# A change to a kernel

A Trainium2 kernel in raw Bass. Each change is traced through the code before it is run; then its result is given, and at the end why.

## The inputs

From the reference program:

~~~python
kernel_name = 'mk_cond_seq_d1_seqx_r4_0dc797'
_drawn_inputs = setup_inputs
def setup_inputs(seed: int=0):
    np.random.seed(seed)
    _w = jnp.asarray
    def _rec_inputs():
        import jax
        import jax.numpy as jnp
        _rk = jax.random.key(seed)
        x = 1.648e-05 + 1 * jax.random.normal(jax.random.fold_in(_rk, 1), (32, 64, 288), jnp.float32)
        _lenS = 64 - jax.random.randint(jax.random.fold_in(_rk, 7), (32,), 0, max(1, 64 // 4) + 1, jnp.int32)
        _lenS2 = 64 - jax.random.randint(jax.random.fold_in(_rk, 8), (32,), 0, max(1, 64 // 4) + 1, jnp.int32)
        cond_1152 = 0.00914911 + 1.00357 * jax.random.normal(jax.random.fold_in(_rk, 11), (32, 288), jnp.float32)
        return (x, cond_1152)
    x, cond_1152 = _rec_inputs()
    def _L0_cond_setup():
        import jax, jax.numpy as jnp
        import numpy as np
        NUM_HEADS = 16
        NUM_EXPERTS = 4
        TOP_K = 2
        LN_EPS = 1e-06
        def _ln(h):
            mu = jnp.mean(h, axis=-1, keepdims=True)
            var = jnp.var(h, axis=-1, keepdims=True)
            return (h - mu) * jax.lax.rsqrt(var + LN_EPS)
        def _modulate(h, shift, scale):
            return h * (1.0 + scale[:, None, :]) + shift[:, None, :]
        key = jax.random.key(seed)
        ks = jax.random.split(key, 12)
        B, N, C = (8, 256, 288)
        H = 4 * C
        E = NUM_EXPERTS
        s = 0.02
        return {'x': jax.random.normal(ks[0], (B, N, C), jnp.float32), 'c': jax.random.normal(ks[1], (B, C), jnp.float32), 'w_adaln': jax.random.normal(ks[2], (C, 6 * C), jnp.float32) * s, 'b_adaln': jnp.zeros((6 * C,), jnp.float32), 'w_qkv': jax.random.normal(ks[3], (C, 3 * C), jnp.float32) * s, 'b_qkv': jnp.zeros((3 * C,), jnp.float32), 'w_proj': jax.random.normal(ks[4], (C, C), jnp.float32) * s, 'b_proj': jnp.zeros((C,), jnp.float32), 'w_gate': jax.random.normal(ks[5], (C, E), jnp.float32) * s, 'w1': jax.random.normal(ks[6], (E, C, H), jnp.float32) * s, 'b1': jnp.zeros((E, H), jnp.float32), 'w2': jax.random.normal(ks[7], (E, H, C), jnp.float32) * s, 'b2': jnp.zeros((E, C), jnp.float32)}
    _L0_cond_all = _L0_cond_setup()
    _L0_cond_in = {k: v for k, v in _L0_cond_all.items() if k in ('w_adaln', 'b_adaln', 'w_qkv', 'b_qkv', 'w_proj', 'b_proj', 'w_gate', 'w1', 'b1', 'w2', 'b2')}
    del _L0_cond_all
    return {'x': x, 'cond_1152': cond_1152, 'L0_cond_w_adaln': _L0_cond_in['w_adaln'], 'L0_cond_b_adaln': _L0_cond_in['b_adaln'], 'L0_cond_w_qkv': _L0_cond_in['w_qkv'], 'L0_cond_b_qkv': _L0_cond_in['b_qkv'], 'L0_cond_w_proj': _L0_cond_in['w_proj'], 'L0_cond_b_proj': _L0_cond_in['b_proj'], 'L0_cond_w_gate': _L0_cond_in['w_gate'], 'L0_cond_w1': _L0_cond_in['w1'], 'L0_cond_b1': _L0_cond_in['b1'], 'L0_cond_w2': _L0_cond_in['w2'], 'L0_cond_b2': _L0_cond_in['b2']}
def setup_inputs(seed=0):
    import zlib
    import numpy as np
    out = dict(_drawn_inputs(seed))
    spreads = {'L0_cond_b_adaln': (0.0, 0.425),
     'L0_cond_b_qkv': (0.0, 0.8),
     'L0_cond_b_proj': (0.0, 0.344),
     'L0_cond_b1': (0.0, 0.8),
     'L0_cond_b2': (0.0, 0.505)}
    factors = {'L0_cond_w_qkv': 7.832,
     'L0_cond_w_proj': 5.242,
     'L0_cond_w_gate': 2.843,
     'L0_cond_w1': 2.678}
    for name, (base, spread) in spreads.items():
        noise = np.random.default_rng([zlib.crc32(name.encode()), seed]).standard_normal(out[name].shape)
        drawn = base * np.exp(spread * noise) if base else spread * noise
        out[name] = jnp.asarray(drawn.astype(out[name].dtype))
    for name, factor in factors.items():
        out[name] = (out[name] * factor).astype(out[name].dtype)
    return out
~~~

## The kernel

This version passes the check below. Parts that the changes do not touch are left out, as marked.

~~~python
from contextlib import ExitStack
import concourse.bass as bass
from concourse import mybir
FP32 = mybir.dt.float32
FP32R = mybir.dt.float32r
I32 = mybir.dt.int32
BF16 = mybir.dt.bfloat16
ALU = mybir.AluOpType
ACT = mybir.ActivationFunctionType
AX = mybir.AxisListType
P = 128
PAIRS = [(0, 0), (0, 3), (3, 0), (1, 1), (1, 4), (4, 1), (2, 2)]
REST, LO = 2, 3
def adaln_moe_kernel(nc, x, cond, w_ada, b_ada, w_qkv, b_qkv, w_proj, b_proj, w_gate, w1, b1, w2, b2, out):
    B, N, C = x.shape
    E, _, H = w1.shape
    NH = 16
    HD = C // NH
    T = B * N
    NT = T // P
    TPC = 4
    NC = NT // TPC
    CT = TPC * P
    BPC = CT // N
    KF = C // P
    CR = C - KF * P
# ... lines 27 to 29 left out
    HG = NH // 4
    HW = 32
    VW = HD + 1
    HJ = H // P
    SCALE = float(HD) ** -0.5
    EPS = 1e-6
    MODN = 6 * C // 4
    IT = 2
    IR = IT * P
    ITEMS = T // IR
    TOP = 2
    MOST = TOP * ITEMS + E - 1
    ALL_ITEMS = MOST + ITEMS + 1
# ... lines 43 to 48 stand in the diff
    SH_A, SC_A, G_A, SH_M, SC_M, G_M = (k * C for k in range(6))
    x_v = x.rearrange("b n c -> (b n) c").rearrange("(i p) c -> p i c", p=P)
    out_v = out.rearrange("b n c -> (b n) c").rearrange("(i p) c -> p i c", p=P)
    SEQS = P // N
    mods_dram = nc.dram_tensor("mods_scratch", [B, 6 * C], FP32, kind="Internal").ap()
    rows_dram = nc.dram_tensor("rows_scratch", [E * REGION, XW], FP32, kind="Internal").ap()
    res_dram = nc.dram_tensor("results_scratch", [TOP * T + IR, C], FP32, kind="Internal").ap()
    res_v = res_dram[0:TOP * T, :].rearrange("(s i p) c -> p s i c", p=P, s=TOP)
    mods_v = mods_dram.rearrange("(i s) c -> s i c", s=SEQS)
    ctx = ExitStack()
    with ctx:
        def sb(name, shape, dt=FP32, scope=ctx):
            return scope.enter_context(nc.sbuf_tensor(name, shape, dt))
        def sem(name):
            return ctx.enter_context(nc.semaphore(name))
        ps = ctx.enter_context(nc.psum_tensor("ps", [P, 8, 512], FP32))
        x_sb = sb("x_sb", [P, NT, C])
        s_att = ExitStack()
        kblk = sb("kblk", [P, HG, BPC, 4, N], BF16, s_att)
        pT = sb("pT", [P, 4, HG, N], FP32, s_att)
# ... lines 69 to 73 left out
        w2_raw = sb("w2_raw", [P, HJ, C])
# ... lines 75 to 87 left out
        w2s = [sb("w2s_0", [P, 2, HJ, C], FP32R)]
# ... lines 89 to 92 left out
        before = sb("before", [P, P])
# ... lines 94 to 121 left out
        item_row = sb("item_row", [P, ALL_ITEMS], I32)
        sa = ExitStack()
        wqk = sb("wqk", [P, 5, 2 * NH, HW], FP32R, sa)
        wv = sb("wv", [P, 5, C], FP32R, sa)
        wp = sb("wp", [P, 5, C], FP32R, sa)
        wg = sb("wg", [P, KT, E], FP32, sa)
        bqk = sb("bqk", [P, 2, HG], FP32, sa)
        bv_b = sb("bv_b", [P, C], FP32, sa)
        bp_b = sb("bp_b", [P, C], FP32, sa)
        stats = sb("stats", [P, NT, 6], FP32, sa)
        mv = sb("mv", [P, NT, 2], FP32, sa)
        rstd = sb("rstd", [P, NT], FP32, sa)
        mv2 = sb("mv2", [P, 2, 2], FP32, sa)
        stats2 = sb("stats2", [P, 2, 6], FP32, sa)
        rstd2 = sb("rstd2", [P, 2], FP32, sa)
        mods1 = sb("mods1", [P, TPC, 2, C], FP32, sa)
        mods2 = sb("mods2", [P, TPC, 3, C], FP32, sa)
        y1 = sb("y1", [P, TPC, CX], FP32, sa)
# ... lines 140 to 148 stand in the diff
        assert 9 * C + KT * B <= TPC * 3 * C
        mods2_flat = mods2[:].rearrange("p i k c -> p (i k c)")
        mod_sb = mods2_flat[0:B, 0:6 * C]
        c_sb = mods2_flat[0:B, 6 * C:9 * C].rearrange("b (k c) -> b k c", c=C)
        sT = mods2_flat[:, 9 * C:9 * C + KT * B].rearrange("p (k b) -> p k b", b=B)
        kTb = sb("kTb", [P, HG, CT], BF16, sa)
        sa.close()
        w1s.append(sb("w1s_1", [P, 5, HJ, P], FP32R))
        w2s.append(sb("w2s_1", [P, 2, HJ, C], FP32R))
        xr = sb("xr", [P, IT, XW])
        xT = sb("xT", [P, 5, IR], FP32R)
        h32 = sb("h32", [P, 2, IR])
        hs = sb("hs", [P, 2, HJ, IR], FP32R)
# ... lines 162 to 169 left out
        ld_c, ld_ada, ld_x, ld_qkv, ld_wp = map(sem, ("ld_c", "ld_ada", "ld_x", "ld_qkv", "ld_wp"))
        ld_bqk, ld_small, ld_b1, ld_w1, ld_w2 = map(sem, ("ld_bqk", "ld_small", "ld_b1", "ld_w1", "ld_w2"))
        ld_mods1, ld_mods2, ld_b2, mods_out, stored = map(
            sem, ("ld_mods1", "ld_mods2", "ld_b2", "mods_out", "stored"))
        ld_rows, pads_out, scattered = sem("ld_rows"), sem("pads_out"), sem("scattered")
        rows_out, rows_sent, results_sent = sem("rows_out"), sem("rows_sent"), sem("results_sent")
        ld_res = [sem(f"ld_res{k}") for k in range(SLOTS)]
        ld_low, low_gated, low_added = sem("ld_low"), sem("low_gated"), sem("low_added")
        ld_gm, ld_x0 = sem("ld_gm"), sem("ld_x0")
        router_chain = sem("router_chain")
        pool_chain, ident_ready, bias_set, consts_ready, pads_ready = map(
            sem, ("pool_chain", "ident_ready", "bias_set", "consts_ready", "pads_ready"))
        wqk_ready, wv_ready, wp_ready, bqk_ready = map(sem, ("wqk_ready", "wv_ready", "wp_ready", "bqk_ready"))
        e_ready, s_ready, sT_done, sT_ready, mod_done, mod_ready = map(
            sem, ("e_ready", "s_ready", "sT_done", "sT_ready", "mod_done", "mod_ready"))
        var1_ready, rstd1_ready = sem("var1_ready"), sem("rstd1_ready")
        dve_chain, passed = sem("dve_chain"), sem("passed")
        y1_norm, y1_ready, t1_done, h1_hi, h1_ready = map(sem, ("y1_norm", "y1_ready", "t1_done", "h1_hi", "h1_ready"))
        qk_done, qk_read, kTb_ready, kblk_zero, kblk_ready, v_done, v_ready = map(sem, ("qk_done", "qk_read", "kTb_ready", "kblk_zero", "kblk_ready", "v_done", "v_ready"))
        mx_done, red_done, mt_done, add_done, st_done = map(
            sem, ("mx_done", "red_done", "mt_done", "add_done", "st_done"))
        exp_done, pv_done, o_ready = map(sem, ("exp_done", "pv_done", "o_ready"))
        ot_done, ox_hi, ox_ready, pj_done, pj_read, x2_ready = map(
            sem, ("ot_done", "ox_hi", "ox_ready", "pj_done", "pj_read", "x2_ready"))
        var2_ready, rstd2_ready, y2_norm, y2_ready, t2_done, yT_ready = map(
            sem, ("var2_ready", "rstd2_ready", "y2_norm", "y2_ready", "t2_done", "yT_ready"))
        lg_done, lg_ready, rmax_ready, rexp_ready, sel_ready, rt_done, rt_read, route_ready, items_ready = map(
            sem, ("lg_done", "lg_ready", "rmax_ready", "rexp_ready", "sel_ready", "rt_done", "rt_read",
                  "route_ready", "items_ready"))
        w1hi, w1_ready, w1_rest, w2hi, w2_ready, t_done, xT_hi, xT_ready, next_kept = map(
            sem, ("w1hi", "w1_ready", "w1_rest", "w2hi", "w2_ready", "t_done", "xT_hi", "xT_ready", "next_kept"))
        h_hi, w_kept = sem("h_hi"), sem("w_kept")
        s1_done, gelu_done, h_ready, s2_done, y_read, y_ready, res_ready = map(
            sem, ("s1_done", "gelu_done", "h_ready", "s2_done", "y_read", "y_ready", "res_ready"))
        block = ctx.enter_context(nc.Block())
        def upto(n):
            return n + 1
# ... lines 207 to 252 left out
        def unit_slot(j):
            half = j % 2
            return ps[:, j // 2 % 4, IR * half:IR * (half + 1)]
        def over_items(eng, e, item, *between):
            eng.wait_ge(items_ready, 1)
            items = eng.value_load(per_expert[0:1, 0, bass.ds(e, 1)], min_val=0, max_val=ITEMS)
            first = eng.value_load(per_expert[0:1, 1, bass.ds(e, 1)], min_val=0, max_val=MOST)
            for k, work in enumerate(between):
                with eng.If(items > k):
                    item(first + k)
                work(first)
            with eng.Fori(len(between), ITEMS) as k:
                with eng.If(k < items):
                    item(first + k)
        @block.sync
        def _(sp):
# ... lines 269 to 273 left out
            sp.dma_start(w_ada_sb[CR:CR + 1, KF, :], b_ada.unsqueeze(0)).then_inc(ld_ada, 16)
            for c in range(1, NC):
                sp.dma_start(x_sb[:, TPC * c:TPC * (c + 1), :],
                             x_v[:, TPC * c:TPC * (c + 1), :]).then_inc(ld_x, 16)
            def send_modulation(half):
                sp.wait_ge(mod_ready, half + 1)
                cols = slice(2 * MODN * half, 2 * MODN * (half + 1))
                sp.dma_start(mods_dram[:, cols], mod_sb[:, cols]).then_inc(mods_out, 16)
                sp.wait_ge(mods_out, 16 * (half + 1))
            def spread(dst, c, first, n, s):
                for q in range(SEQS):
                    sp.dma_start(dst[N * q:N * (q + 1)],
                                 mods_v[q, bass.ds(TPC * c, TPC), first:first + n * C].rearrange(
                                     "i (k c) -> i k c", c=C).partition_broadcast(N)).then_inc(s, 16)
# ... lines 288 to 290 left out
            with sp.Fori(0, NC - 1) as c:
# ... lines 292 to 298 left out
            spread(mods2, NC - 1, G_A, 3, ld_mods2)
            sp.wait_ge(mx_done, upto(NT))
            load_split(sp, w1_raw, w1[0], ld_w1)
            sp.wait_ge(pv_done, upto(NT))
            sp.dma_start(w2_raw[:], w2[0].rearrange("(p j) c -> p j c", j=HJ)).then_inc(ld_w2, 16)
# ... lines 304 to 320 stand in the diff
                wait_apart(sp, t_done, upto(IT * n + IT))
                wait_apart(sp, next_kept, upto(n + 1))
                load_rows(n + 1)
            def load_next(e):
# ... lines 325 to 331 stand in the diff
            with sp.Fori(0, E - 2) as e:
                over_items(sp, e, item, lambda first: None, lambda first: None, lambda first: load_next(e + 1))
            def load_gates(first):
                for q in range(SEQS):
                    sp.dma_start(gm[N * q:N * (q + 1), :, :],
                                 mods_v[q, :, G_M:G_M + C].partition_broadcast(N)).then_inc(ld_gm, 16)
# ... lines 338 to 344 stand in the diff
            over_items(sp, E - 1, item, load_low)
            before_last = sp.value_load(per_expert[0:1, 1, E - 1:E], min_val=0, max_val=MOST)
            items = sp.value_load(per_expert[0:1, 0, E - 1:E], min_val=0, max_val=ITEMS)
            sp.wait_ge(results_sent, upto(items + before_last))
# ... lines 349 to 360 left out
        def _(pool):
            nc.gpsimd.memset(ident[:], 0.0).then_inc(pool_chain, 1)
            pool.wait_ge(pool_chain, 1)
            nc.gpsimd.affine_select(out=ident[:], in_=ident[:], compare_op=ALU.not_equal, fill=1.0, base=0,
                                    pattern=[[-1, P]], channel_multiplier=1).then_inc(ident_ready, 1)
            nc.gpsimd.memset(bqk[:, 0, :], 0.0).then_inc(bias_set, 1)
            nc.gpsimd.memset(bqk[:, 1, :], 1.0).then_inc(bias_set, 1)
# ... lines 368 to 374 stand in the diff
            pool.wait_ge(pool_chain, 3)
            start_counts(pool, rows_sent, results_sent)
            nc.gpsimd.affine_select(out=tri[:], in_=tri[:], compare_op=ALU.is_gt, fill=0.0, base=0,
                                    pattern=[[1, E], [-1, E]], channel_multiplier=0).then_inc(consts_ready, 1)
            nc.gpsimd.memset(ones[:], 1.0).then_inc(consts_ready, 1)
            nc.gpsimd.memset(before[:], 1.0).then_inc(router_chain, 1)
            nc.gpsimd.memset(pad_rows[:], 0.0).then_inc(router_chain, 1)
            pool.wait_ge(router_chain, 2)
            nc.gpsimd.affine_select(out=before[:], in_=before[:], compare_op=ALU.is_gt, fill=0.0, base=0,
                                    pattern=[[1, P]], channel_multiplier=-1).then_inc(consts_ready, 1)
            nc.gpsimd.iota(pad_rows[:, :, CX + E:XW].bitcast(I32), pattern=[[1, IT], [0, E]], base=TOP * T,
                           channel_multiplier=IT).then_inc(consts_ready, 1)
            nc.gpsimd.iota(token_i[:], pattern=[[P, NT]], base=0, channel_multiplier=1).then_inc(consts_ready, 1)
            nc.gpsimd.iota(first_i[:], pattern=[[REGION, E], [IR, ITEMS]], base=0,
                           channel_multiplier=0).then_inc(consts_ready, 1)
            nc.gpsimd.iota(number_i[:], pattern=[[1, ALL_ITEMS]], base=0, channel_multiplier=0).then_inc(consts_ready, 1)
            def rstd1(tiles, n, links):
                pool.wait_ge(var1_ready, n)
                nc.gpsimd.tensor_scalar(rstd[:, tiles], mv[:, tiles, 1], EPS, None, ALU.add).then_inc(pool_chain, 1)
# ... lines 394 to 396 left out
            def modulate1(c, links):
                pool.wait_ge(ld_mods1, 16 * SEQS * c + 16 * SEQS)
                for i in range(TPC):
                    y = y1[:, i, 0:C]
                    pool.wait_ge(y1_norm, upto(TPC * c + i + 1))
                    nc.gpsimd.tensor_tensor(y, y, mods1[:, i, 1, :], ALU.mult).then_inc(pool_chain, 1)
                    pool.wait_ge(pool_chain, links + 2 * i + 1)
                    nc.gpsimd.tensor_tensor(y1[:, i, C:CX].rearrange("p (r n) -> p r n", n=CR),
                                            rep_last(y, REP - 1), rep_last(mods1[:, i, 0, :], REP - 1),
                                            ALU.add).then_inc(pool_chain, 1)
                    pool.wait_ge(pool_chain, links + 2 * i + 2)
                    nc.gpsimd.tensor_tensor(y, y, mods1[:, i, 0, :], ALU.add).then_inc(y1_ready, 1)
            def tile_norm(t, c, links):
                wait_apart(pool, var2_ready, upto(TPC * c + t + 1))
                nc.gpsimd.tensor_scalar(rstd2[:, t % 2:t % 2 + 1], mv2[:, t % 2, 1:2], EPS, None,
                                        ALU.add).then_inc(pool_chain, 1)
# ... lines 413 to 417 left out
                nc.gpsimd.tensor_tensor(y, y, mods2[:, t, 2, :], ALU.mult).then_inc(pool_chain, 1)
                pool.wait_ge(pool_chain, links + 1)
                nc.gpsimd.tensor_tensor(y2[:, t, C:CX].rearrange("p (r n) -> p r n", n=CR),
                                        rep_last(y, REP - 1), rep_last(mods2[:, t, 1, :], REP - 1),
                                        ALU.add).then_inc(pool_chain, 1)
                pool.wait_ge(pool_chain, links + 2)
                nc.gpsimd.tensor_tensor(y, y, mods2[:, t, 1, :], ALU.add).then_inc(y2_ready, 1)
            def chunk(c, more):
                links = BEFORE + LINKS * c
                pool.wait_ge(ld_mods2, 16 * SEQS * c + 16 * SEQS)
# ... lines 428 to 437 left out
                pool.sem_inc(rows_sent, 1)
            def send_rows(h, c):
                wait_apart(pool, route_ready, upto(2 * c + h + 1))
                for i in (2 * h, 2 * h + 1):
                    for choice in range(TOP):
                        nc.gpsimd.indirect_dma_start(
                            rows_dram, bass.IndirectOffsetOnAxis(ap=places[:, choice, i, 0:1], axis=0), y2[:, i, :],
# ... lines 445 to 447 left out
            rstd1(slice(0, TPC), 1, 4)
# ... lines 449 to 452 left out
            rstd1(slice(TPC, NT), 2, BEFORE)
            with pool.Fori(0, NC - 1) as c:
                chunk(c, True)
            chunk(NC - 1, False)
            def item(n):
                wait_apart(pool, y_ready, upto(n + 1))
                for i in range(IT):
                    nc.gpsimd.indirect_dma_start(
                        res_dram, bass.IndirectOffsetOnAxis(ap=item_to[:, i:i + 1], axis=0), y_out[:, i, :],
# ... lines 462 to 465 left out
            def expert(e, q):
                def rest_lo(first):
                    wait_apart(pool, w1hi, upto(KT * e + 2 * KT))
                    for r in (1, 3):
                        rr = slice(CR * r, CR * (r + 1))
                        nc.gpsimd.tensor_tensor(w1s[1 - q][rr, REST], w1_in[rr, KF], w1s[1 - q][rr, REST],
                                                ALU.subtract).then_inc(w1_rest, 1)
# ... lines 473 to 479 stand in the diff
                if c == 0:
                    pool.wait_ge(ld_low, 16)
                    pool.wait_ge(ld_gm, 16 * SEQS)
                tiles = slice(TPC * c, TPC * (c + 1))
                nc.gpsimd.tensor_tensor(res_low[:, tiles], res_low[:, tiles], gm[:, tiles], ALU.mult).then_inc(low_gated, 1)
                pool.wait_ge(low_gated, c + 1)
                nc.gpsimd.tensor_tensor(x_sb[:, tiles], x_sb[:, tiles], res_low[:, tiles], ALU.add).then_inc(low_added, 1)
# ... lines 487 to 490 left out
            over_items(pool, E - 1, item, *[lambda first, c=c: add_low(c) for c in range(NC)])
        @block.scalar
        def _(act):
# ... lines 494 to 496 left out
            act.dma_start(bv_b[:], b_qkv[2 * C:3 * C].partition_broadcast(P)).then_inc(ld_small, 16)
            act.dma_start(bp_b[:], b_proj.partition_broadcast(P)).then_inc(ld_small, 16)
            act.wait_ge(bias_set, 2)
            for qk in range(2):
                for i in range(4):
                    act.dma_start(bqk[HW * i:HW * i + HD, qk, :],
                                  b_qkv[qk * C:(qk + 1) * C].rearrange("(g i d) -> i d g", i=4, d=HD)[i],
# ... lines 504 to 569 left out
            def w2_hi(e, q):
                wait_apart(act, ld_w2, 16 * e + 16)
                nc.scalar.activation(w2s[q][:, 0], w2_raw[:], ACT.Copy).then_inc(w2hi, 1)
            def prepare(n):
                for i in range(IT):
                    wait_apart(act, t_done, upto(IT * n + i + 1))
                    copy(xT[:, 0:KT, P * i:P * (i + 1)],
                         ps[:, 6 + i, 0:KT * P].rearrange("p (k t) -> p k t", t=P)).then_inc(xT_hi, 1)
            def expert(e, q):
                def item(n):
# ... lines 580 to 586 left out
                def next_w1(first):
                    with act.If(e < E - 1):
                        wait_apart(act, s2_done, upto(IT * first))
                        w1_hi(e + 1, 1 - q)
                def next_w2(first):
                    with act.If(e < E - 1):
                        w2_hi(e + 1, 1 - q)
# ... lines 594 to 598 left out
            act.wait_ge(rows_sent, upto(NC))
# ... lines 600 to 604 left out
        def _(dve):
# ... lines 606 to 611 left out
            def split_weight(dst, raw, s):
                for k in range(KT):
                    last = V.tensor_copy(dst(k), raw(k))
# ... lines 615 to 617 left out
                for r in (1, 3):
                    rr = slice(CR * r, CR * (r + 1))
                    last = V.tensor_tensor(dst(REST)[rr], raw(KF)[rr], dst(REST)[rr], ALU.subtract)
                last.then_inc(s, 1)
# ... lines 622 to 625 left out
            V.tensor_tensor(c_sb[:, 2, :], c_sb[:, 2, :], c_sb[:, 0, :], ALU.mult).then_inc(s_ready, 1)
            dve.wait_ge(sT_done, 1)
            V.tensor_copy(sT[:, 0:KF, :], ps[:, 0, 0:KF * B].rearrange("p (k b) -> p k b", b=B))
            V.tensor_copy(sT[0:CR, KF, :], ps[0:CR, 0, KF * B:KT * B]).then_inc(sT_ready, 1)
            def stats1(tiles):
                for t in tiles:
                    last = V.bn_stats(stats[:, t, :], x_sb[:, t, :])
                link(last)
                for t in tiles:
                    last = V.bn_aggr(mv[:, t, :], stats[:, t, :])
                last.then_inc(var1_ready, 1)
            def modulation(half):
                dve.wait_ge(mod_done, half + 1)
                cols = slice(2 * MODN * half, 2 * MODN * (half + 1))
                link(V.tensor_copy(mod_sb[:, cols].rearrange("b (g n) -> b g n", n=MODN),
                                   ps[0:B, 4 + 2 * half:6 + 2 * half, 0:MODN]))
                scale = mod_sb[:, (SC_A, SC_M)[half]:(SC_A, SC_M)[half] + C]
                V.tensor_scalar(scale, scale, 1.0, None, ALU.add).then_inc(mod_ready, 1)
# ... lines 644 to 647 left out
            qk_raw = wqkv_raw[:, :, 0:2 * C].rearrange("p k (h d) -> p k h d", d=HD)
            split_weight(lambda s: wqk[:, s, :, 0:HD], lambda k: qk_raw[:, k], wqk_ready)
# ... lines 650 to 652 left out
            V.tensor_scalar(bqk[:, 0, :], bqk[:, 0, :], SCALE, None, ALU.mult).then_inc(bqk_ready, 1)
            def rest_of_start():
                dve.wait_ge(ld_wp, SPLIT_LD)
                split_weight(lambda s: wp[:, s, :], lambda k: wp_raw[:, k, :], wp_ready)
                modulation(1)
                dve.wait_ge(ld_x, 16 * (NC - 1))
# ... lines 659 to 664 stand in the diff
                         h_ready, xT_ready, next_kept, y_read, y_ready, w1_ready, w1_rest, w2_ready)
            V.tensor_copy(token[:], token_i[:])
            V.tensor_copy(i_number[:], number_i[:])
            link(V.tensor_copy(i_first[:], first_i[:]))
            link(V.tensor_copy(count[:], i_first[:, :, 0]))
            def x_tile(c, i):
                return x_sb[:, bass.ds(TPC * c + i, 1), :].rearrange("p a c -> p (a c)")
            def norm1(c):
                dve.wait_ge(t1_done, upto(TPC * c))
                for i in range(TPC):
                    V.tensor_scalar(y1[:, i, 0:C], x_tile(c, i),
                                    mv[:, bass.ds(TPC * c + i, 1), 0:1].rearrange("p a b -> p (a b)"),
                                    rstd[:, bass.ds(TPC * c + i, 1)], ALU.subtract, ALU.mult).then_inc(y1_norm, 1)
            def lo_of_tile(dst, src):
                V.tensor_tensor(dst[:, LO:LO + KF], src[:, 0:KF], dst[:, 0:KF], ALU.subtract)
                lo = slice(2 * CR, P)
                return V.tensor_tensor(dst[lo, REST], src[lo, KF], dst[lo, REST], ALU.subtract)
            def neg_max(t, c):
                dve.wait_ge(mx_done, upto(TPC * c + t + 1))
                dve.wait_ge(mt_done, upto(TPC * c + t))
                V.tensor_reduce(mpad[:].rearrange("p g (i w) -> p g i w", w=HW)[:, :, :, HD],
                                ps[:, 0:2, :].rearrange("p b (g i k) -> p (b g) i k", i=4, k=N),
                                AX.X, ALU.max, negate=True).then_inc(red_done, 1)
            def add_max(t, c):
                dve.wait_ge(mt_done, upto(TPC * c + t + 1))
                q = qT[:, :, P * (t % TPC):P * (t % TPC + 1)]
# ... lines 691 to 707 stand in the diff
            def norm2(i, c):
                wait_apart(dve, rstd2_ready, upto(TPC * c + i + 1))
                dve.wait_ge(rows_sent, upto(c))
                V.tensor_scalar(y2[:, i, 0:C], x_tile(c, i), mv2[:, i % 2, 0:1], rstd2[:, i % 2:i % 2 + 1],
                                ALU.subtract, ALU.mult).then_inc(y2_norm, 1)
            def job(name, c, bank, base):
                kind, i = name
                n = upto(TPC * c + i + 1)
                if kind == "T1":
                    dve.wait_ge(h1_hi, n)
                    lo_of_tile(h1[:, :, P * i:P * (i + 1)],
                               ps[:, bank, 0:KT * P].rearrange("p (k t) -> p k t", t=P)).then_inc(h1_ready, 1)
                elif kind == "QK":
                    if i == 0:
                        dve.wait_ge(mx_done, upto(TPC * c))
                    dve.wait_ge(kTb_ready, upto(HG * c + i + 1))
                    for h in range(4):
                        rows = slice(HW * h, HW * (h + 1))
                        last = V.tensor_copy(kblk[rows, i, :, h, :], kTb[rows, i].rearrange("p (b n) -> p b n", n=N))
# ... lines 727 to 734 stand in the diff
                               ).then_inc(ox_ready, 1)
                elif kind == "PJ":
                    dve.wait_ge(pj_done, n)
                    V.tensor_tensor(pj[:, i % 2, :], ps[:, bank, 0:C], bp_b[:], ALU.add).then_inc(pj_read, 1)
                    dve.wait_ge(ld_mods2, 16 * SEQS * c + 16 * SEQS)
                    dve.wait_ge(pj_read, n)
                    link(V.tensor_tensor(pj[:, i % 2, :], pj[:, i % 2, :], mods2[:, i, 0, :], ALU.mult), base)
                    V.tensor_tensor(x_tile(c, i), x_tile(c, i), pj[:, i % 2, :], ALU.add).then_inc(x2_ready, 1)
# ... lines 743 to 746 left out
                elif kind == "LG":
                    dve.wait_ge(lg_done, n)
                    V.tensor_copy(logits[:, i, :], ps[:, bank, 0:E]).then_inc(lg_ready, 1)
                elif kind == "RT":
                    route(i, c, bank, base)
            def select(h, c, base):
                n = upto(2 * c + h + 1)
                own = logits[:, 2 * h:2 * h + 2, :]
                l_j = own.unsqueeze(2).broadcast_to([P, 2, E, E])
                l_e = own.unsqueeze(3).broadcast_to([P, 2, E, E])
# ... lines 757 to 761 left out
                V.tensor_tensor(r_exp[:], own, r_max[:].unsqueeze(2).broadcast_to([P, 2, E]),
                                ALU.subtract).then_inc(rmax_ready, 1)
                eq16 = r_eq[:].rearrange("p t e j -> p t (e j)")
                tri16 = tri[:].rearrange("p e j -> p (e j)").unsqueeze(1).broadcast_to([P, 2, E * E])
# ... lines 766 to 769 left out
            def route(h, c, bank, base):
# ... lines 771 to 777 left out
                V.tensor_tensor(count[:], count[:], ps[:, bank, 2 * E:3 * E], ALU.add).then_inc(rt_read, 1)
# ... lines 779 to 790 left out
                V.scalar_tensor_tensor(y2[:, 2 * h:2 * h + 2, CX + E:XW].bitcast(I32), r_pos[:], float(T),
                                       token[:, bass.ds(TPC * c + 2 * h, 2)].unsqueeze(2).broadcast_to([P, 2, E]),
                                       ALU.mult, ALU.add).then_inc(route_ready, 1)
# ... lines 794 to 828 left out
            with dve.Fori(0, NC - 1) as c:
                chunk(c, True, LINKS * c)
                assert chain[0] - before == LINKS, chain[0] - before
            chain[0] = before + LINKS * (NC - 1)
            chunk(NC - 1, False, 0)
            link(V.tensor_tensor(i_in[:], i_first[:], count[:].unsqueeze(2).broadcast_to([P, E, ITEMS]), ALU.is_lt))
            link(V.tensor_reduce(i_n[:], i_in[:], AX.X, ALU.add))
            V.tensor_scalar(i_skip[:], i_n[:], -float(IR), float(REGION), ALU.mult, ALU.add)
            link(V.tensor_tensor(i_tri[:], tri[:], i_n[:].unsqueeze(1).broadcast_to([P, E, E]), ALU.mult))
            link(V.tensor_reduce(i_before[:], i_tri[:], AX.X, ALU.add))
            link(V.tensor_tensor(i_from[:], i_number[:].unsqueeze(2).broadcast_to([P, ALL_ITEMS, E - 1]),
                                 i_before[:, 1:E].unsqueeze(1).broadcast_to([P, ALL_ITEMS, E - 1]), ALU.is_ge))
            link(V.tensor_tensor(i_from[:], i_from[:], i_skip[:, 0:E - 1].unsqueeze(1).broadcast_to(
                [P, ALL_ITEMS, E - 1]), ALU.mult))
            link(V.tensor_reduce(i_row[:], i_from[:], AX.X, ALU.add))
            V.scalar_tensor_tensor(item_row[:], i_number[:], float(IR), i_row[:], ALU.mult, ALU.add)
            V.tensor_copy(per_expert[:, 0], i_n[:])
            V.tensor_copy(per_expert[:, 1], i_before[:])
# ... lines 847 to 852 stand in the diff
                    last = V.tensor_tensor(w1s[q][:, LO + k], w1_in[:, k], w1s[q][:, k], ALU.subtract)
                last.then_inc(w1_ready, 1)
            def prepare(n):
                for i in range(IT):
                    dve.wait_ge(xT_hi, upto(IT * n + i + 1))
                    lo_of_tile(xT[:, :, P * i:P * (i + 1)],
                               ps[:, 6 + i, 0:KT * P].rearrange("p (k t) -> p k t", t=P)).then_inc(xT_ready, 1)
            def keep_next(n):
                wait_apart(dve, ld_rows, 16 * n + 16)
                V.tensor_copy(next_w[:], xr[:, :, CX:XW]).then_inc(next_kept, 1)
            def expert(e, q):
                def item(n):
                    dve.wait_ge(s2_done, upto(IT * n))
                    for j in range(HJ):
# ... lines 867 to 869 left out
                        V.tensor_tensor(hs[:, 1, j, :], h32[:, j % 2, :], hs[:, 0, j, :],
                                        ALU.subtract).then_inc(h_ready, 1)
                    wait_apart(dve, results_sent, upto(n))
                    wait_apart(dve, next_kept, upto(n + 1))
                    V.tensor_copy(item_w[:], next_w[:, :, bass.ds(e, 1)].rearrange("p i a -> p (i a)"))
                    V.tensor_copy(item_to[:], next_w[:, :, bass.ds(E + e, 1)].rearrange(
# ... lines 876 to 879 left out
                    for i in range(IT):
                        dve.wait_ge(s2_done, upto(IT * n + i + 1))
                        V.tensor_tensor(y_add[:, i, :], ps[:, 4 + i, 0:C],
                                        b2_b[:, bass.ds(e, 1), :].rearrange("p a c -> p (a c)"), ALU.add
                                        ).then_inc(y_read, 1)
                    wait_apart(dve, y_read, upto(IT * n + IT))
                    for i in range(IT):
                        ins = V.tensor_scalar(y_out[:, i, :], y_add[:, i, :], item_w[:, i:i + 1], None, ALU.mult)
                    ins.then_inc(y_ready, 1)
# ... lines 889 to 895 stand in the diff
            for r in (1, 3):
# ... lines 897 to 903 stand in the diff
            dve.wait_ge(ld_b2, 16 * E)
            with dve.Fori(0, E // 2) as e:
                expert(2 * e, 0)
                expert(2 * e + 1, 1)
            dve.wait_ge(low_added, NC)
            for k in range(NT // FT):
                tiles = slice(FT * k, FT * (k + 1))
                dve.wait_ge(ld_res[k % SLOTS], 16 * (k // SLOTS + 1))
                link(V.tensor_tensor(res[:, k % SLOTS], res[:, k % SLOTS], gm[:, tiles], ALU.mult))
                V.tensor_tensor(x_sb[:, tiles, :], x_sb[:, tiles, :], res[:, k % SLOTS], ALU.add).then_inc(res_ready, 1)
        @block.tensor
        def _(pe):
            M = nc.tensor.matmul
            def split_matmul(out_ap, stat, mov):
                for n, (a, b) in enumerate(PAIRS):
                    last = M(out_ap, stat(a), mov(b), start=(n == 0), stop=(n == len(PAIRS) - 1))
                return last
            pe.wait_ge(ident_ready, 2)
            pe.wait_ge(s_ready, 1)
            for k in range(KT):
                n = P if k < KF else CR
                last = nc.tensor.transpose(ps[0:n, 0, B * k:B * (k + 1)], c_sb[:, 2, P * k:P * k + n], ident[0:B, 0:B])
            last.then_inc(sT_done, 1)
            pe.wait_ge(sT_ready, 1)
            pe.wait_ge(ld_ada, 3 * 16)
            for g in range(4):
                cols = slice(MODN * g, MODN * (g + 1))
                o = ps[0:B, 4 + g, 0:MODN]
                for k in range(KT):
                    n = P if k < KF else CR + 1
                    last = M(o, sT[0:n, k, :], w_ada_sb[0:n, k, cols], start=(k == 0), stop=(k == KF))
                if g % 2 == 1:
                    last.then_inc(mod_done, 1)
            def transpose_tile(rows, bank):
                for k in range(KT):
                    last = nc.tensor.transpose(ps[:, bank, P * k:P * (k + 1)], rows[:, P * k:P * (k + 1)], ident[:])
# ... lines 940 to 946 left out
            def job(name, c, bank):
# ... lines 948 to 962 left out
                elif kind == "OT":
                    pe.wait_ge(o_ready, n)
                    transpose_tile(o_sb[:, i % 2, :], bank).then_inc(ot_done, 1)
# ... lines 966 to 972 left out
                elif kind == "LG":
                    pe.wait_ge(yT_ready, n)
                    for k in range(KT):
                        rows = slice(0, P if k < KF else CR)
                        last = M(ps[:, bank, 0:E], yT[rows, i % 2, k, :], wg[rows, k, :],
                                 start=(k == 0), stop=(k == KF))
                    last.then_inc(lg_done, 1)
                elif kind == "RT":
# ... lines 981 to 986 left out
                    M(o[2], ones[:], r_sel[:, 1], start=False, stop=True).then_inc(rt_done, 1)
            def max_scores(t, c):
# ... lines 989 to 992 left out
                for g in range(HG):
                    for q in range(SEQS):
                        first = P * (t % TPC) + N * q
                        last = M(ps[N * q:N * (q + 1), g // 2, 4 * N * (g % 2):4 * N * (g % 2 + 1)],
                                 qTb[:, g, first:first + N],
                                 kblk[:, g, SEQS * (t % TPC) + q].rearrange("p i n -> p (i n)"), start=True, stop=True)
                last.then_inc(mx_done, 1)
            def move_max(t, c):
                pe.wait_ge(red_done, upto(TPC * c + t + 1))
                for g in range(HG):
                    last = nc.tensor.transpose(ps[:, 0, P * g:P * (g + 1)], mpad[:, g, :], ident[:])
                last.then_inc(mt_done, 1)
            def scores(t, c):
                pe.wait_ge(add_done, upto(TPC * c + t + 1))
                pe.wait_ge(o_ready, upto(TPC * c + t))
                for q in range(SEQS):
                    toks = slice(P * t + N * q, P * t + N * (q + 1))
                    for g in range(HG):
                        for i in range(4):
                            rows = slice(HW * i, HW * (i + 1))
                            last = M(ps[N * q:N * (q + 1), 4 + i, N * g:N * (g + 1)], kT[rows, g, toks],
                                     qT[rows, g, toks], start=True, stop=True)
                last.then_inc(st_done, 1)
            def weigh_values(t, c, half):
                if half == 0:
# ... lines 1018 to 1027 stand in the diff
                pe.wait_ge(qk_read, upto(2 * HG * c + 2 * HG))
                pe.wait_ge(v_ready, upto(TPC * c + 1))
                pe.wait_ge(yT_ready, upto(TPC * c))
                pe.wait_ge(lg_ready, upto(TPC * c))
# ... lines 1032 to 1063 left out
            with pe.Fori(0, NC - 1) as c:
                chunk(c, True)
            chunk(NC - 1, False)
            def prepare(n):
                wait_apart(pe, ld_rows, 16 * n + 16)
                pe.wait_ge(xT_ready, upto(IT * n))
                for i in range(IT):
                    transpose_tile(xr[:, i, :], 6 + i).then_inc(t_done, 1)
            def expert(e, q):
                def item(n):
                    pe.wait_ge(xT_ready, upto(IT * n + IT))
                    for j in range(HJ):
                        pe.wait_ge(gelu_done, upto(HJ * n + max(j // 2 * 2 - 6, 0)))
# ... lines 1077 to 1082 stand in the diff
                        for j in range(HJ):
                            if i == 0:
                                pe.wait_ge(h_ready, upto(HJ * n + j + 1))
                            for k, (a, b) in enumerate(((0, 0), (0, 1), (1, 0))):
                                last = M(ps[:, 4 + i, 0:C], hs[:, a, j, rows], w2s[q][:, b, j, :],
                                         start=(j == 0 and k == 0), stop=(j == HJ - 1 and k == 2))
# ... lines 1089 to 1095 stand in the diff
            with pe.Fori(0, E // 2) as e:
                expert(2 * e, 0)
                expert(2 * e + 1, 1)
_INS = ["x", "cond_1152", "L0_cond_w_adaln", "L0_cond_b_adaln", "L0_cond_w_qkv", "L0_cond_b_qkv", "L0_cond_w_proj",
# ... lines 1100 to 1115 left out
~~~

## The check

Each version is built for the chip and then run in the instruction-level simulator with its race detector on. The run must end, and the outputs must be finite and agree with the reference within bounds. A version can fail by a data race, a semaphore race, a deadlock, NaN or inf, wrong values, a read of memory that it has not written, or a refusal by the build. The simulator fills memory that was never written with NaN and refuses most reads of bytes that still belong to an earlier tile. The race detector takes semaphore waits and drains, with what follows from them, as order. Queue order serves between TensorE's matmuls and transposes, except in the row-tile case below; on another engine it does not order a compute instruction's write after an earlier compute instruction's read, whatever the distance. It also counts as data races, when nothing orders them, two engines on one PSUM bank and 32-partition quadrant, reads included; two matmuls from different row tiles of one tiling mode into one bank and quadrant; and two Pool instructions in which different Q7 cores both read or both write the same 16 partitions, the cores being counted from each operand's start partition. A wait on an engine's compute instruction covers its earlier compute instructions. Most reads of SBUF or PSUM bytes last written under another tensor's name are refused, padding included.

## Change 1, to the kernel above

~~~diff
--- before.py
+++ after.py
@@ -43,6 +43,7 @@
     REGION = T + 2 * IR
     XW = CX + 2 * E
     FT = 2
+    POOL_J = 3
     SLOTS = 4
     FAR = 2.0 ** 15
     assert E * REGION < FAR
@@ -140,9 +141,9 @@
         y2 = sb("y2", [P, TPC, XW], FP32, sa)
         yT = sb("yT", [P, 2, KT, P], FP32, sa)
         h1 = sb("h1", [P, 5, CT], FP32R, sa)
-        va = sb("va", [P, TPC, NH, VW], FP32, sa)
+        va = sb("va", [P, TPC, NH, SEQS, VW], FP32, sa)
         mpad = sb("mpad", [P, HG, P], FP32, sa)
-        rden = sb("rden", [P, NH], FP32, sa)
+        rden = sb("rden", [N, 2, NH // 2, SEQS], FP32, sa)
         o_sb = sb("o_sb", [P, 2, CX], FP32, sa)
         ox = sb("ox", [P, 2, 5, P], FP32R, sa)
         pj = sb("pj", [P, 2, C], FP32, sa)
@@ -304,17 +305,20 @@
             sp.wait_ge(items_ready, 1)
             end = [sp.value_load(per_expert[0:1, 2, e:e + 1], min_val=REGION * e, max_val=REGION * e + T)
                    for e in range(E)]
+            def load_rows(n):
+                row = sp.value_load(item_row[0:1, bass.ds(n, 1)], min_val=0, max_val=E * REGION - IR)
+                sp.dma_start(xr[:], rows_dram[bass.ds(row, IR), :].rearrange("(i p) c -> p i c", p=P)
+                             ).then_inc(ld_rows, 16)
+            sp.wait_ge(rows_sent, upto(NC))
+            with sp.If(end[0] >= IR):
+                load_rows(0)
             for e in range(E):
                 for n in range(2 if e == E - 1 else 1):
                     sp.dma_start(rows_dram[bass.ds(end[e] + IR * n, IR), :].rearrange("(p j) c -> p j c", j=IT),
                                  pad_rows[:]).then_inc(pads_out, 16)
-            sp.wait_ge(rows_sent, upto(NC))
             sp.wait_ge(pads_out, 16 * (E + 1))
-            def load_rows(n):
-                row = sp.value_load(item_row[0:1, bass.ds(n, 1)], min_val=0, max_val=E * REGION - IR)
-                sp.dma_start(xr[:], rows_dram[bass.ds(row, IR), :].rearrange("(i p) c -> p i c", p=P)
-                             ).then_inc(ld_rows, 16)
-            load_rows(0)
+            with sp.If(end[0] < IR):
+                load_rows(0)
             for e in range(E):
                 sp.dma_start(b2_b[:, e, :], b2[e, :].partition_broadcast(P)).then_inc(ld_b2, 16)
             def item(n):
@@ -325,7 +329,7 @@
                 sp.wait_ge(w1_ready, upto(e + 1))
                 sp.wait_ge(w1_rest, upto(2 * e + 2))
                 load_split(sp, w1_raw, w1[bass.ds(e + 1, 1), :, :].rearrange("a c h -> (a c) h"), ld_w1)
-                sp.wait_ge(w2_ready, upto(e + 1))
+                sp.wait_ge(w2_ready, upto(2 * e + 2))
                 sp.dma_start(w2_raw[:, :, :],
                              w2[bass.ds(e + 1, 1), :, :].rearrange("a (p j) c -> (a p) j c", j=HJ)).then_inc(ld_w2, 16)
             load_next(0)
@@ -338,7 +342,7 @@
             def load_low(first):
                 sp.wait_ge(w1_ready, upto(E))
                 sp.wait_ge(w1_rest, upto(2 * E))
-                sp.wait_ge(w2_ready, upto(E))
+                sp.wait_ge(w2_ready, upto(2 * E))
                 sp.wait_ge(results_sent, upto(first))
                 sp.dma_start(res_low[:], res_v[:, 0]).then_inc(ld_low, 16)
             over_items(sp, E - 2, item, load_gates)
@@ -368,7 +372,7 @@
             nc.gpsimd.memset(wqk[:, 0:3].bitcast(FP32), 0.0).then_inc(pads_ready, 1)
             nc.gpsimd.memset(wqk[:, 3:5].bitcast(FP32), 0.0).then_inc(pads_ready, 1)
             nc.gpsimd.memset(minus_half[:], -0.5).then_inc(pool_chain, 1)
-            nc.gpsimd.memset(va[:], 1.0).then_inc(consts_ready, 1)
+            nc.gpsimd.memset(va[:], 0.0).then_inc(consts_ready, 1)
             nc.gpsimd.memset(mpad[:], 0.0).then_inc(consts_ready, 1)
             start_counts(pool, y1_ready, y2_ready, rstd2_ready)
             nc.gpsimd.memset(tri[:], 1.0).then_inc(pool_chain, 1)
@@ -473,7 +477,7 @@
                     wait_apart(pool, w1_rest, upto(2 * e + 4))
                 def w2_lo(first):
                     wait_apart(pool, w2hi, upto(e + 2))
-                    nc.gpsimd.tensor_tensor(w2s[1 - q][:, 1], w2_raw[:], w2s[1 - q][:, 0],
+                    nc.gpsimd.tensor_tensor(w2s[1 - q][:, 1, :POOL_J], w2_raw[:, :POOL_J], w2s[1 - q][:, 0, :POOL_J],
                                             ALU.subtract).then_inc(w2_ready, 1)
                 over_items(pool, e, item, rest_lo, w2_lo)
             def add_low(c):
@@ -659,6 +663,8 @@
                 stats1(range(TPC, NT))
                 dve.wait_ge(ld_small, 4 * 16)
             dve.wait_ge(consts_ready, 9)
+            for q in range(SEQS):
+                V.memset(va[N * q:N * (q + 1), :, :, q, HD], 1.0)
             dve.wait_ge(rstd1_ready, 1)
             start_counts(dve, kblk_ready, y1_norm, h1_ready, v_ready, red_done, add_done, o_ready, ox_ready, pj_read,
                          x2_ready, var2_ready, y2_norm, lg_ready, rmax_ready, sel_ready, rt_read, route_ready,
@@ -691,17 +697,14 @@
                 V.tensor_tensor(q, q, ps[:, 0, :].rearrange("p (g q) -> p g q", q=P), ALU.add).then_inc(add_done, 1)
             def normalise(t, c, base):
                 dve.wait_ge(pv_done, upto(TPC * c + t + 1))
+                o_ps = ps[0:N, 4:6, 0:NH // 2 * SEQS * VW].rearrange("p b (h q d) -> p b h q d", q=SEQS, d=VW)
+                o_heads = o_sb[:, t % 2, 0:C].rearrange("p (b h d) -> p b h d", b=2, d=HD)
                 for q in range(SEQS):
-                    rows = slice(N * q, N * (q + 1))
-                    o_ps = ps[rows, 4 + q, 0:NH * VW].rearrange("p (h d) -> p h d", d=VW)
-                    last = V.reciprocal(rden[rows, :], o_ps[:, :, HD])
+                    last = V.reciprocal(rden[:, :, :, q], o_ps[:, :, :, q, HD])
                 link(last, base)
                 for q in range(SEQS):
-                    rows = slice(N * q, N * (q + 1))
-                    o_ps = ps[rows, 4 + q, 0:NH * VW].rearrange("p (h d) -> p h d", d=VW)
-                    last = V.tensor_tensor(o_sb[rows, t % 2, 0:C].rearrange("p (h d) -> p h d", d=HD),
-                                           o_ps[:, :, 0:HD], rden[rows, :].unsqueeze(2).broadcast_to([N, NH, HD]),
-                                           ALU.mult)
+                    last = V.tensor_tensor(o_heads[N * q:N * (q + 1)], o_ps[:, :, :, q, 0:HD],
+                                           rden[:, :, :, q].unsqueeze(3).broadcast_to([N, 2, NH // 2, HD]), ALU.mult)
                 link(last, base)
                 V.tensor_copy(o_sb[:, t % 2, C:CX].rearrange("p (r n) -> p r n", n=CR),
                               rep_last(o_sb[:, t % 2, :], REP - 1)).then_inc(o_ready, 1)
@@ -727,8 +730,12 @@
                     last.then_inc(kblk_ready, 1)
                 elif kind == "V":
                     dve.wait_ge(v_done, n)
-                    V.tensor_tensor(va[:, i, :, 0:HD], ps[:, bank, 0:C].rearrange("p (h d) -> p h d", d=HD),
-                                    bv_b[:].rearrange("p (h d) -> p h d", d=HD), ALU.add).then_inc(v_ready, 1)
+                    for q in range(SEQS):
+                        rows = slice(N * q, N * (q + 1))
+                        last = V.tensor_tensor(va[rows, i, :, q, 0:HD],
+                                               ps[rows, bank, 0:C].rearrange("p (h d) -> p h d", d=HD),
+                                               bv_b[rows].rearrange("p (h d) -> p h d", d=HD), ALU.add)
+                    last.then_inc(v_ready, 1)
                 elif kind == "OT":
                     dve.wait_ge(ox_hi, n)
                     lo_of_tile(ox[:, i % 2], ps[:, bank, 0:KT * P].rearrange("p (k t) -> p k t", t=P)
@@ -847,6 +854,10 @@
             link(V.tensor_copy(per_expert[:, 2], count[:]))
             dve.sem_inc(items_ready, 1)
             w1_in = w1_raw[:].rearrange("p k (q j) -> p k j q", j=HJ)
+            def w2_lo(e, q):
+                dve.wait_ge(w2hi, upto(e + 1))
+                V.tensor_tensor(w2s[q][:, 1, POOL_J:], w2_raw[:, POOL_J:], w2s[q][:, 0, POOL_J:],
+                                ALU.subtract).then_inc(w2_ready, 1)
             def w1_lo(e, q):
                 dve.wait_ge(w1hi, upto(KT * e + KF))
                 for k in range(KF):
@@ -889,7 +900,10 @@
                 def next_w1(first):
                     with dve.If(e < E - 1):
                         w1_lo(e + 1, 1 - q)
-                over_items(dve, e, item, next_w1)
+                def next_w2(first):
+                    with dve.If(e < E - 1):
+                        w2_lo(e + 1, 1 - q)
+                over_items(dve, e, item, next_w1, next_w2)
             start_counts(dve, h_hi, w_kept)
             w1_lo(0, 0)
             dve.wait_ge(w1hi, upto(KT))
@@ -897,7 +911,9 @@
                 rr = slice(CR * r, CR * (r + 1))
                 V.tensor_tensor(w1s[0][rr, REST], w1_in[rr, KF], w1s[0][rr, REST], ALU.subtract).then_inc(w1_rest, 1)
             dve.wait_ge(w2hi, upto(1))
-            V.tensor_tensor(w2s[0][:, 1], w2_raw[:], w2s[0][:, 0], ALU.subtract).then_inc(w2_ready, 1)
+            V.tensor_tensor(w2s[0][:, 1, :POOL_J], w2_raw[:, :POOL_J], w2s[0][:, 0, :POOL_J],
+                            ALU.subtract).then_inc(w2_ready, 1)
+            w2_lo(0, 0)
             dve.wait_ge(rows_sent, upto(NC))
             keep_next(0)
             prepare(0)
@@ -1018,10 +1034,10 @@
                     pe.wait_ge(v_ready, upto(TPC * c + t + 1))
                     wait_apart(pe, exp_done, upto(TPC * c + t + 1))
                 for h in range(NH // 2 * half, NH // 2 * (half + 1)):
-                    for q in range(SEQS):
-                        rows = slice(N * q, N * (q + 1))
-                        last = M(ps[rows, 4 + q, VW * h:VW * (h + 1)], pT[rows, h % 4, h // 4, :],
-                                 va[rows, t, h, :], start=True, stop=True)
+                    width = SEQS * VW
+                    first = width * (h % (NH // 2))
+                    last = M(ps[0:N, 4 + half, first:first + width], pT[:, h % 4, h // 4, :],
+                             va[:, t, h].rearrange("p q d -> p (q d)"), start=True, stop=True)
                 if half == 1:
                     last.then_inc(pv_done, 1)
             def chunk(c, more):
@@ -1077,6 +1093,7 @@
                         split_matmul(unit_slot(j), lambda a: w1s[q][:, a, j, :],
                                      lambda b: xT[:, b, :]).then_inc(s1_done, 1)
                     prepare(n + 1)
+                    pe.wait_ge(w2_ready, upto(2 * e + 2))
                     pe.wait_ge(y_read, upto(IT * n))
                     for i in range(IT):
                         rows = slice(P * i, P * (i + 1))
@@ -1089,7 +1106,6 @@
                         last.then_inc(s2_done, 1)
                 pe.wait_ge(w1_ready, upto(e + 1))
                 pe.wait_ge(w1_rest, upto(2 * e + 2))
-                pe.wait_ge(w2_ready, upto(e + 1))
                 over_items(pe, e, item)
             pe.wait_ge(items_ready, 1)
             prepare(0)
~~~

### Trace

1. Hunks in order.
 - Constants: `POOL_J = 3`.
 - SBUF: `va` becomes [128,4,16,2,19], `rden` becomes [64,2,8,2].
 - SP start: `load_rows(0)` moves ahead of the pad DMAs when `end[0] >= IR`, otherwise stays after them; rows_dram, xr, `ld_rows`, `pads_out`.
 - SP `load_next` and `load_low`: `w2_ready` thresholds doubled.
 - Pool: `va` memset to 0; `w2_lo` covers only j<3.
 - DVE start: ones written into `va[..., q, HD]`.
 - `normalise`: reads `ps[0:64, 4:6]`, both sequences.
 - `V` job: one write per sequence.
 - DVE `w2_lo` for j>=3, `next_w2`, and the start-up split.
 - PE: one K=128 matmul per head; the `w2_ready` wait moves into `item`.

2. Sizes. N=64, C=288, NH=16, HD=18, VW=19, SEQS=2, TPC=4, NC=4, E=4, HJ=9, IR=256, REGION=2560. `va` goes from 4864 to 9728 bytes per partition and `rden` from 64 to 128, so `sa` grows by 4928. The tensors made after `sa.close()` share that space; w1s_1, w2s_1, xr, xT, h32 and hs already take 72512 bytes, and lines 162 to 169 add more. With the scopes of lines 69 to 121 left out no total can be formed.

3. Does the growth move an overlap into danger? Before `va`, the `sa` tensors keep their places (about 84 KB), so the overlays of w1s_1, w2s_1, xr and hs see the same tensors as before. What shifts is `mpad` to `kTb`, under tensors of lines 162 to 169. Those are used with the items, after `rows_sent`; `o_sb`, `ox` and `pj` feed x, then routing, then `rows_sent`, so their last accesses come earlier. Nothing printed breaks this.

4. Who writes all of `va`? Pool memsets 0 with an increment of `consts_ready`. Its increments are va, mpad, tri, ones, before, pad_rows, token_i, first_i and number_i: nine. DVE waits `consts_ready, 9`, then writes 1.0 at column HD for q=0 on partitions 0-63 and q=1 on 64-127. The `V` job writes only columns 0:HD of each sequence's own block. The cross blocks stay 0, since no other printed line writes `va`. PE waits `v_ready` of tile t, incremented by the second of the two `V` writes, and that wait covers the first write and the earlier memsets. Closed.

5. Values of the matmul. `scores` puts keys on partitions (kT is stationary) and queries on columns, at `N*q` for sequence q. So pT is [128 keys, 64 queries] per head, and pT.T @ va gives [64, 2*19]; block q sums only over keys of sequence q, because the other rows are 0. Column 18 gives the denominator. Head h lands in bank 4+h//8 at 38*(h%8): head 0 at 0, head 7 ends at 304, head 8 in bank 5 at 0. 304 fits the 512 columns. Each group is one matmul with `start=True`; by the Trainium skill's PSUM page this clears bits, not data, over the bank, so earlier heads' results stay. pT comes from exp and is finite, so the zero products are 0. Closed.

6. PSUM order. Half 0 writes bank 4 after `exp_done` of tile t. If exp is announced once per tile, as the threshold TPC*c+t+1 says, bank 5 is free too. `normalise` waits `pv_done`, incremented at half 1, and PE matmuls complete in program order. The next `scores` waits `o_ready`, incremented after `normalise`'s reads and links. The matmul now spans all 128 rows, so two row tiles no longer arise in PV. Closed.

7. `normalise` operands. The reciprocals read [64,2,8] from `ps[0:64]` into `rden[:, :, :, q]`. Each product has out [64,2,8,18], one PSUM input and one SBUF input, with three free dims as `select` uses. Output for q=1 starts at partition 64 while the inputs start at 0. Is that a hang? The VectorE page's hang needs two SBUF tensor inputs in different quadrants; here there is one, and a changed output quadrant only holds the instruction. Heads split as `(b h d)`, matching bank and h%8. Two `link` calls remain, so the LINKS assert holds. The link after the products also orders the next tile's `rden` writes after these reads.

8. Early `load_rows(0)`. Can it read rows not yet written, or race with the pads? With end[0]>=256, expert 0 has at least one item and item 0 starts at row 0, so rows 0-255 are real and scattered before `rows_sent`. Pads for expert 0 start at end[0]>=256; the other regions start at 2560 or later. Disjoint. With end[0]<256 the load follows the `pads_out` wait. Exactly one branch runs, so `ld_rows` gets 16 once. Later loads follow the pads wait. `item_row` is covered by `items_ready`. Closed.

9. `w2_ready` counts. DVE's start count makes 1. Start-up adds two: 3 = upto(2). Each next expert adds one from Pool and one from DVE: 5, 7, 9 = upto(8) = upto(2*E). Could a later increment stand in for a missing one? Expert e+1's increments need `w2hi` of e+1, which needs `ld_w2`, and SP issues that load only after `w2_ready` reaches upto(2*e+2), both increments of e. So each threshold is the full set up to e; which engine finishes last does not matter. The DMA into w2_raw follows both readers, and ACT's read through `w2hi`. Closed.

10. DVE writing `w2s[1-q][:, 1, 3:]` against PE's reads for expert e-1: ACT's `next_w1` waits `s2_done, upto(IT*first)` and ACT's `next_w2` is expected after it; DVE's `w2_lo` waits `w2hi`. Pool writes j<3, DVE j>=3, disjoint. PE waits `w2_ready` inside `item`, before the first read of w2s; an expert with no items reads none. Two DVE inputs both start at partition 0. Closed.

11. Deadlock through DVE's new wait. In expert e DVE stops after item first+1 until `w2hi` of e+1. Its load was issued by SP in expert e-1 (or by `load_next(0)`), after `w2_ready` for e, which DVE gave in expert e-1. ACT must reach `w2_hi(e+1)` without DVE's item first+2. ACT's `over_items` call is among lines left out (594 to 598). If its slots are `next_w1, next_w2`, as defined, ACT arrives after item first+1, which DVE has served. A later slot would make ACT need DVE's `h32` releases and hang; no printed line shows that. PE's wait at e=0 is met by DVE before `prepare(0)`. No cycle in print.

12. Weighing. No fault found in the printed code. Riskiest new access: the K=128 read of `va`, closed by the memset to 0 with `consts_ready, 9` and by `v_ready`. The residual risks are ACT's hidden slot order and the unsummed space. Forecast: it should pass.

Verdict before the run: it passes the check (chance of passing: 80 in 100).

### Result

The version passed the check.

## Why change 1 passed

A near version failed with a data race:

~~~text
RaceCondition: Serialization hazard (Pool instruction with Q7 core 0 writing SBUF partitions 64-79 then Pool instruction with Q7 core 4 writing SBUF partitions 64-79): the earlier instruction is Pool instruction #15 and engine Pool is only synchronized with Pool instructions through #13 when the current instruction issues; two Q7 cores both reading, or both writing, the same 16 SBUF partitions at the same time can corrupt data and hang the Pool engine (seen on trn2 hardware). Make the Pool engine wait for the earlier instruction's completion before it issues the current one.
Earlier instruction:
[cut]
~~~

From that version to this one:

~~~diff
--- before.py
+++ after.py
@@ -178,5 +178,5 @@
         ld_low, low_gated, low_added = sem("ld_low"), sem("low_gated"), sem("low_added")
         ld_gm, ld_x0 = sem("ld_gm"), sem("ld_x0")
-        router_chain, va_zero = sem("router_chain"), sem("va_zero")
+        router_chain = sem("router_chain")
         pool_chain, ident_ready, bias_set, consts_ready, pads_ready = map(
             sem, ("pool_chain", "ident_ready", "bias_set", "consts_ready", "pads_ready"))
@@ -373,8 +373,5 @@
             nc.gpsimd.memset(wqk[:, 3:5].bitcast(FP32), 0.0).then_inc(pads_ready, 1)
             nc.gpsimd.memset(minus_half[:], -0.5).then_inc(pool_chain, 1)
-            nc.gpsimd.memset(va[:], 0.0).then_inc(va_zero, 1)
-            pool.wait_ge(va_zero, 1)
-            for q in range(SEQS):
-                nc.gpsimd.memset(va[N * q:N * (q + 1), :, :, q, HD], 1.0).then_inc(consts_ready, 1)
+            nc.gpsimd.memset(va[:], 0.0).then_inc(consts_ready, 1)
             nc.gpsimd.memset(mpad[:], 0.0).then_inc(consts_ready, 1)
             start_counts(pool, y1_ready, y2_ready, rstd2_ready)
@@ -666,5 +663,7 @@
                 stats1(range(TPC, NT))
                 dve.wait_ge(ld_small, 4 * 16)
-            dve.wait_ge(consts_ready, 10)
+            dve.wait_ge(consts_ready, 9)
+            for q in range(SEQS):
+                V.memset(va[N * q:N * (q + 1), :, :, q, HD], 1.0)
             dve.wait_ge(rstd1_ready, 1)
             start_counts(dve, kblk_ready, y1_norm, h1_ready, v_ready, red_done, add_done, o_ready, ox_ready, pj_read,
~~~

The easiest place to break was the preparation of `va`, which needs zeros everywhere and a 1.0 at column HD of each sequence's own half. The passing version keeps one Pool write, `nc.gpsimd.memset(va[:], 0.0)`, starting at partition 0. DVE does the half-partition writes, `V.memset(va[N * q:N * (q + 1), :, :, q, HD], 1.0)`, after `dve.wait_ge(consts_ready, 9)`. Nine increments arrive (va, mpad, tri, ones, before, pad_rows, token_i, first_i, number_i), so the zeros precede the ones. PE reads after `v_ready`, from later DVE writes.

The near version wrote the ones on Pool. With q=1 the operand starts at partition 64, so Q7 core 0 writes 64-79. The next compute instruction, `nc.gpsimd.memset(mpad[:], 0.0)`, starts at 0, so core 4 writes 64-79. The message says Pool was synchronized only through #13; #15 and its successor are likely the q=1 memset and the `mpad` memset, with #13 likely the zero fill that `va_zero` waits on. The tensors differ, but the deciding rule, from the message and the check, concerns partitions: two unordered Pool instructions in which different cores write the same 16. In the passing version the `va` and `mpad` memsets both start at 0 over all partitions, so each core keeps its own.

On a chip. No chip run of this version is shown, and a pass in the simulator leaves that open.

The trace in hindsight. Step 4 decided it: nine `consts_ready` increments, then the DVE ones, then `v_ready`. The recounts hold: 4928 bytes of growth, head 7 ending at column 304, `w2_ready` at 3, 5, 7, 9. The trace never tested the Pool core rule on the two memsets, which is what the near version met; they keep one core map. Step 2 left the space total open and step 3 rested on lines 162 to 169; the build and the run settle both for this version. Step 10 and step 11 guessed ACT's hidden slot order; the run ended, so no deadlock arose from it with these inputs.

To carry over. When a Pool write is narrowed to a partition range that starts above 0, count its Q7 cores from that start and compare them with neighbouring Pool instructions, even on other tensors, unless a wait separates them.
